# Compressed interaction network with embedding gathers and a dense top tower

A Trainium2 kernel in raw Bass, and a series of changes to it. Each change is traced through the code, then its result is given.

The kernel runs 16 groups of four tiles, with five engine programs ordered only by semaphores. gpsimd gathers embedding rows by indirect DMA, builds the pair products for layer0 from group 1 on and spreads the fields into bdiag. The tensor engine accumulates layer0 in p0, computes ten layer-1 banks per tile in the yb ring and forms gram products in pq. The scalar and vector engines scale the banks, and the vector engine sums them in acc and folds them into x2. After the last group, a second cross layer and three top layers run on high and low halves or on plain fp32 operands.

## The kernel

This version passes the check below. Parts that the changes do not touch are left out, as marked.

~~~python
from contextlib import ExitStack
import concourse.bass as bass
from concourse import mybir
F32 = mybir.dt.float32
F32R = mybir.dt.float32r
I32 = mybir.dt.int32
ALU = mybir.AluOpType
ACT = mybir.ActivationFunctionType
AX = mybir.AxisListType
P = 128
BATCH, FIELDS, DIM, HID = 512, 39, 16, 128
CTX = 16
TOP1, TOP2 = 512, 256
TILE_B = P // DIM
TILES = 4
GROUP_B = TILE_B * TILES
GROUP_N = P * TILES
GROUPS = BATCH // GROUP_B
NT = GROUPS * TILES
QUARTERS = P // GROUP_B
PER_Q = -(-FIELDS // QUARTERS)
SHORT_Q = FIELDS - PER_Q * (QUARTERS - 1)
COLS = QUARTERS * PER_Q
REPS, CHUNKS = 3, 7
ROWS = REPS * FIELDS
LAST_ROWS = 2 * FIELDS
HALF = (FIELDS - 1) // 2
BANK_F = 4
BANKS = -(-FIELDS // BANK_F)
LAST_F = FIELDS - BANK_F * (BANKS - 1)
GRAM = FIELDS + 1
ACT_BANKS = (1, 2, 4, 5, 7, 8, 9)
DVE_BANKS = (0, 3, 6)
N_ACT, N_DVE = len(ACT_BANKS), len(DVE_BANKS)
ACT_RING, DVE_RING = 4, 2
RING = ACT_RING + DVE_RING
N_ACC = 2
BEGINS = DVE_BANKS[0:N_ACC]
PARTS = N_ACC * BANK_F + 1
DVE_ORDER = (("sum before", 8), ("scale", 0), ("sum before", 9), ("scale", 3), ("sum", 1), ("sum", 2),
             ("sum", 4), ("fold before", 0), ("scale", 6), ("sum", 5), ("sum", 7), ("sum", 6))
SUM_ORDER = (1, 2, 4, 5, 7, 6, 8, 9)
N_SUM = len(SUM_ORDER)
GRAM_AT = 3
GRAM_COPY_AT = 4
GATHERS_OF_TILE = (2, 4, 4, 0)
LAYER0_SLOTS = ((0, 4), (0, 9), (1, 4), (1, 8), (2, 4), (2, 9), (3, 4))
HIGH_SLOT = (3, 4)
FIRST_LAYER0_SLOTS = ((1, 8), (2, 0), (2, 2), (2, 5), (2, 8), (3, 1), (3, 4))
FIRST_DIMS_SLOT, FIRST_THREE_SLOT = (0, 9), (2, 3)
NEXT_TURN_SLOT, NEXT_COPY_SLOT = (0, 0), (0, 0)
NEXT_DIMS = 3
# ... lines 53 to 55 left out
LOW_AT = 4
Z0_AT = 6
DIMS_SLOT = (0, 2)
THREE_SLOT = (2, 0)
TURN_SLOT = (2, 6)
COPY_SLOT = (2, 7)
WARM = 24
DIMS_TURN = 7
EARLY = 4
PLAIN = 8
SPLIT_RING = 4
CTX_AT = (0, 32, 64)
CTX_ROWS = CTX_AT[2] + CTX
H1_AT, H2_AT = 0, TOP1 // P
CTX_TURN_SLOT, CTX_COPY_SLOT = (1, 1), (1, 2)
def fields_of(m):
    return BANK_F if m < BANKS - 1 else LAST_F
def tower(nc, dense_ctx, ids, table, bases, W_top1, b_top1, W_top2, b_top2, W_top3,
          W0, b0, W1, b1, W2, b2, out):
    ctx = ExitStack()
    with ctx:
        def sb(name, shape, dt=F32):
            return ctx.enter_context(nc.sbuf_tensor(name, shape, dt))
        def pb(name):
            return ctx.enter_context(nc.psum_tensor(name, [P, 512], F32))
        def sem(name):
            return ctx.enter_context(nc.semaphore(name))
# ... lines 83 to 123 left out
        pairs = late[0:ROWS, :].rearrange("p (c n) -> p c n", c=CHUNKS)
        wt1 = late[:, 0:3 * TOP1].rearrange("p (c n) -> p c n", c=3)
        wt2 = late[:, 3 * TOP1:3 * TOP1 + TOP1 // P * TOP2].rearrange("p (c n) -> p c n", n=TOP2)
        wt1c = late[0:CTX_ROWS, 5 * GROUP_N:6 * GROUP_N]
        wt1h, wt1l = spare[0:3], spare[3:6]
        z1_at, z2_at = (slice(k * BATCH, (k + 1) * BATCH) for k in range(SPLIT_RING - 2, SPLIT_RING))
        zh = [spare[6][:, :], w1h[:, z1_at], w1h[:, z2_at]]
        zl = [spare[7][:, :], w1l[:, z1_at], w1l[:, z2_at]]
        h1 = [gram[:, H1_AT + c, :] for c in range(TOP1 // P)]
        h2 = [gram[:, H2_AT + c, :] for c in range(TOP2 // P)]
        shifted = [flat[:, 13312 + i * TILES * ROWS:13312 + (i + 1) * TILES * ROWS].rearrange("p (t r) -> p t r", t=TILES)
                   for i in range(4)]
        w2h, w2l = w1h, w1l
        gram_h = [b[:, :] for b in x1h] + [w1h[:, i * BATCH:(i + 1) * BATCH] for i in range(SPLIT_RING - 2)]
        gram_l = [b[:, :] for b in x1l] + [w1l[:, i * BATCH:(i + 1) * BATCH] for i in range(SPLIT_RING - 2)]
        x0d = nc.dram_tensor("x0_scratch", [2, 2 * FIELDS, GROUP_N], F32, kind="Internal").ap()
        yb = [pb(f"yb{i}") for i in range(RING)]
# ... lines 141 to 196 left out
        ctx_low = sem("ctx_low")
        z0_biased = sem("z0_biased")
        z_high = sem("z_high")
        z_low = sem("z_low")
        z2_low = sem("z2_low")
        bias_ready = sem("bias_ready")
        h1_done = sem("h1_done")
        h1_ready = sem("h1_ready")
        h2_done = sem("h2_done")
        h2_ready = sem("h2_ready")
        y_done = sem("y_done")
        y_ready = sem("y_ready")
        y_out = sem("y_out")
        def y_bank(t, m):
            if m in ACT_BANKS:
                return ya[(t * N_ACT + ACT_BANKS.index(m)) % ACT_RING]
            return yd[(t * N_DVE + DVE_BANKS.index(m)) % DVE_RING]
        def sums_by(T, m):
            return T * N_SUM + SUM_ORDER.index(m) + 1
        def at_least(T, n):
            return not isinstance(T, int) or T >= n
        W_BANKS = -(-FIELDS // 4)
        W0_BANKS = -(-CHUNKS // 4)
        TURNS = W0_BANKS + W_BANKS + W2_FIRST
        def w2_columns(b0, b1):
            return slice(4 * b0 * HID, min(4 * b1, FIELDS) * HID)
        def w2_piece(b):
            return sum(b >= cut for cut in W2_PIECES[1:])
        def w2_before(T, m):
            return sum(slot < (T, m) for slot in W2_SLOTS)
        def split_weights(b):
            j = PLAIN + 4 * b
            return j * HID, min(j + 4, FIELDS) * HID
        W2_SPLITS = -(-(FIELDS - PLAIN) // 4)
        w2flat = w2t[:, :, :].rearrange("p j h -> p (j h)")
        def samples(eng, g, u, quarters):
            for h in quarters:
                eng.dma_start(embt[u * GROUP_B:(u + 1) * GROUP_B, :, h * PER_Q:(h + 1) * PER_Q],
                              embq[u][h * GROUP_B:(h + 1) * GROUP_B, :, :]).then_inc(embt_in, 16)
        def columns(eng, dst, u, done, tiles):
            for t in tiles:
                b = u * GROUP_B + t * TILE_B
                eng.dma_start(dst[:, t, :], embt[b:b + TILE_B, :, :]).then_inc(done, 16)
        block = ctx.enter_context(nc.Block())
        @block.sync
        def _(sp):
            sp.dma_start(ids_all[:, 0, :], ids[:, 0, :]).then_inc(ids_in, 16)
            sp.dma_start(ids_all[:, 1:GROUPS, :], ids[:, 1:GROUPS, :]).then_inc(ids_rest, 16)
            sp.dma_start(w0raw, W0).then_inc(w0_in, 16)
            sp.dma_start(w1raw, W1).then_inc(w1_in, 16)
            w = w2_columns(W2_PIECES[0], W2_PIECES[1])
            sp.dma_start(w2flat[:, w], W2[:, w]).then_inc(w2_in[0], 16)
            with nc.allow_non_contiguous_dma(reason="a few bias columns"):
                sp.dma_start(wt3[:, :], W_top3.rearrange("(c p) n -> p (c n)", p=P)).then_inc(small_in, 16)
                sp.dma_start(bt1[:, :], b_top1.rearrange("(c p) -> p c", p=P)).then_inc(small_in, 16)
                sp.dma_start(bt2[:, :], b_top2.rearrange("(c p) -> p c", p=P)).then_inc(small_in, 16)
            def store_fields(g, u):
                sp.wait_ge(x0r_ready, g + 1)
                sp.dma_start(x0d[u, :, :], x0r[0:2 * FIELDS, :]).then_inc(x0d_out, 16)
# ... lines 256 to 266 left out
            def early_columns(g, u):
                if at_least(g, 1):
                    sp.wait_ge(x0t3_ready, g)
                    sp.sem_inc(sp_waited, 1)
                sp.wait_ge(embt_in, (g + 1) * (16 * QUARTERS))
                columns(sp, x0a, u, x0a_in, range(TILES))
            def load_w2(h):
                w = w2_columns(W2_PIECES[h], W2_PIECES[h + 1])
                sp.dma_start(w2flat[:, w], W2[:, w]).then_inc(w2_in[h], 16)
# ... lines 276 to 283 left out
            def period(g, u, more=2):
                if more > 0:
                    if at_least(g, 1):
                        sp.wait_ge(act_scaled, g * (TILES * N_ACT))
                        sp.sem_inc(sp_waited, 1)
                        sp.wait_ge(dve_scaled, g * (TILES * N_DVE))
                        sp.sem_inc(sp_waited, 1)
                        sp.wait_ge(bdiag_ready, g * TILES)
                    columns(sp, x0t[1 - u], 1 - u, x0t_in[1 - u], range(TILES))
                if more > 1:
                    prepare(g + 2, u)
# ... lines 295 to 306 left out
            for at in CTX_AT:
                sp.dma_start(dctx[:, :, at:at + CTX], dense_ctx.rearrange("(c p) n -> p c n", p=P)).then_inc(ctx_in, 16)
            period(1, 1)
            with sp.Fori(1, GROUPS // 2 - 1) as it:
                period(it * 2, 0)
                period(it * 2 + 1, 1)
            period(GROUPS - 2, 0, 1)
            sp.wait_ge(l0_done, GROUPS)
            sp.dma_start(wt1, W_top1[0:3 * P, :].rearrange("(c p) n -> p c n", p=P)).then_inc(dense_in, 16)
            sp.wait_ge(late_clear, 1)
            for at in CTX_AT:
                sp.dma_start(wt1c[at:at + CTX, :], W_top1[3 * P:3 * P + CTX, :]).then_inc(dense_in, 16)
            sp.dma_start(wt2, W_top2.rearrange("(c p) n -> p c n", p=P)).then_inc(dense_in, 16)
            sp.wait_ge(y_ready, 1)
            sp.dma_start(out.rearrange("b n -> n b"), yrow).then_inc(y_out, 16)
            sp.wait_ge(y_out, 16)
        @block.gpsimd
        def _(pool):
            def rows_of(g, u):
                pool.tensor_tensor(idx[u][:, 0:SHORT_Q], ids_all[:, g, 0:SHORT_Q] if isinstance(g, int) else
                                   ids_all[:, bass.ds(g, 1), 0:SHORT_Q].rearrange("p g i -> p (g i)"),
                                   base[:, 0:SHORT_Q], ALU.add).then_inc(idx_ready, 1)
                n = (QUARTERS - 1) * GROUP_B
                pool.tensor_tensor(idx[u][0:n, SHORT_Q:PER_Q], ids_all[0:n, g, SHORT_Q:PER_Q] if isinstance(g, int) else
                                   ids_all[0:n, bass.ds(g, 1), SHORT_Q:PER_Q].rearrange("p g i -> p (g i)"),
                                   base[0:n, SHORT_Q:PER_Q], ALU.add).then_inc(idx_ready, 1)
            def gather(u, i):
                n = P if i < SHORT_Q else (QUARTERS - 1) * GROUP_B
                pool.indirect_dma_start(emb[u][0:n, i, :], None, table[:, :],
                                        bass.IndirectOffsetOnAxis(idx[u][0:n, i:i + 1], 0)).then_inc(gathered[u], 16)
# ... lines 337 to 350 left out
            for u in range(2):
                pool.memset(emb[u][:, :, :], 0.0).then_inc(consts, 1)
            pool.memset(dctx[:, :, :], 0.0).then_inc(consts, 1)
            pool.wait_ge(consts, 9)
            pool.wait_ge(ids_in, 16 * 2)
            for u in range(2):
                if u == 1:
                    pool.wait_ge(ids_rest, 16)
                rows_of(u, u)
                pool.wait_ge(idx_ready, 2 * (u + 1))
                for i in range(PER_Q):
                    if u == 1:
                        pool.wait_ge(w_hi, W0_BANKS + W_BANKS - PER_Q + i + 1)
                    gather(u, i)
            pool.wait_ge(embq_ready, 1)
            rows_of(2, 0)
            pool.wait_ge(idx_ready, 2 * 3)
            for i in range(PER_Q):
                if i < CHUNKS:
                    pool.wait_ge(pairs_ready, i + 1)
                gather(0, i)
            def spread(g, t, u):
                T = g * TILES + t
                if t == 0:
                    pool.wait_ge(x0t_in[u], (g + 2 - u) * (8 * TILES))
                if at_least(T, 2):
                    pool.wait_ge(gram_done, T - 1)
                pool.tensor_tensor(bdiag[t % 2][:, :, 0:FIELDS],
                                   mask[:, :, None].to_broadcast([P, TILE_B, FIELDS]),
                                   x0t[u][:, t, None, 0:FIELDS].to_broadcast([P, TILE_B, FIELDS]),
                                   ALU.mult).then_inc(bdiag_ready, 1)
            def pair_chunk(g, c):
                rows = ROWS if c < CHUNKS - 1 else LAST_ROWS
                if c == 0:
                    pool.wait_ge(x0r_ready, g + 1)
                if c in (0, EARLY):
                    pool.wait_ge(rolled_in[c // EARLY], g * (16 * REPS))
                pool.tensor_tensor(pairs[0:rows, c, :], pairs[0:rows, c, :], x0r[0:rows, :],
                                   ALU.mult).then_inc(pairs_ready, 1)
            def period(g, u, after):
                todo = list(range(PER_Q)) if after > 2 else []
                for t in range(TILES):
                    if t == 0 and after > 2:
                        pool.wait_ge(embq_ready, g + 2)
                        rows_of(g + 3, 1 - u)
                        pool.wait_ge(idx_ready, 2 * (g + 4))
                    spread(g, t, u)
                    for i in range(GATHERS_OF_TILE[t]):
                        if todo:
                            gather(1 - u, todo.pop(0))
                    if t == 0 and after > 0:
                        for c in range(EARLY, CHUNKS):
                            pair_chunk(g + 1, c)
                    if t == TILES - 1 and after > 1:
                        for c in range(EARLY):
                            pair_chunk(g + 2, c)
            for c in range(EARLY):
                pair_chunk(1, c)
            period(0, 0, 3)
            with pool.Fori(0, GROUPS // 2 - 2) as it:
                period(it * 2 + 1, 1, 3)
                period(it * 2 + 2, 0, 3)
            period(GROUPS - 3, 1, 2)
            period(GROUPS - 2, 0, 1)
            pool.wait_ge(l0_done, GROUPS)
            pool.memset(wt1c, 0.0).then_inc(late_clear, 1)
            def split_dense(t):
                if t == 0:
                    pool.wait_ge(dense_in, 16 * 5)
                    for c in range(3):
                        pool.tensor_copy(wt1h[c][:, :], wt1[:, c, :]).then_inc(dense_split, 1)
                if t == 1:
                    pool.wait_ge(dense_split, 3)
                    for c in range(3):
                        pool.tensor_tensor(wt1l[c][:, :], wt1[:, c, :], wt1h[c][:, :].bitcast(F32),
                                           ALU.subtract).then_inc(dense_split, 1)
                if t == 2:
                    low = slice(CTX_AT[2], CTX_AT[2] + CTX)
                    pool.wait_ge(late_clear, 1)
                    pool.tensor_copy(ctx_w[:, :], wt1c).then_inc(dense_split, 1)
                    pool.wait_ge(dense_split, 7)
                    pool.tensor_tensor(ctx_w[low, :], wt1c[low, :], ctx_w[low, :].bitcast(F32), ALU.subtract).then_inc(dense_split, 1)
                    pool.wait_ge(dense_split, 8)
            for t in range(TILES):
                spread(GROUPS - 1, t, 1)
                split_dense(t)
            pool.wait_ge(z_high, 1)
            pool.tensor_tensor(zl[0], z0raw[:, :], zh[0].bitcast(F32), ALU.subtract).then_inc(z_low, 1)
            for b in range(W2_SPLITS):
                lo, hi = split_weights(b)
                pool.wait_ge(w2_high, b + 1)
                pool.tensor_tensor(w2l[:, lo:hi], w2flat[:, lo:hi], w2h[:, lo:hi].bitcast(F32),
                                   ALU.subtract).then_inc(w2_low, 1)
            pool.wait_ge(z_high, 2)
            pool.tensor_tensor(zl[1], gram[:, FIELDS, :], zh[1].bitcast(F32), ALU.subtract).then_inc(z_low, 1)
        @block.scalar
        def _(act):
            act.dma_start(base[:, :], bases).then_inc(ids_in, 16)
            act.wait_ge(ids_in, 16 * 2)
            with nc.allow_non_contiguous_dma(reason="a few bias columns"):
                act.dma_start(b0c[:, :], b0.rearrange("(p n) -> p n", n=1)).then_inc(small_in, 16)
                act.dma_start(b2c[:, :], b2.rearrange("(p n) -> p n", n=1)).then_inc(small_in, 16)
            act.dma_start(b1c[:, :], b1.rearrange("(a h) -> a h", a=1).to_broadcast([P, HID])).then_inc(b1_in, 16)
            def copy_weights(n):
                act.wait_ge(w_turned, n + 1)
                if n < W0_BANKS:
                    for i in range(4 * n, min(4 * n + 4, CHUNKS)):
                        rows = ROWS if i < CHUNKS - 1 else LAST_ROWS
                        op = act.activation(w0t[0:rows, i, :], yb[n % RING][0:rows, (i % 4) * HID:(i % 4 + 1) * HID], ACT.Copy)
                    op.then_inc(w_hi, 1)
                else:
                    j = 4 * (n - W0_BANKS)
                    w = min(4, FIELDS - j) * HID
                    act.activation(w1h[:, j * HID:j * HID + w], yb[n % RING][:, 0:w], ACT.Copy).then_inc(w_hi, 1)
            def copy_fields(g):
                act.wait_ge(x0_turned, g + 1)
                if at_least(g, 1):
                    act.wait_ge(pairs_ready, g * CHUNKS)
                act.activation(x0r[:, :], pq[0:ROWS, :], ACT.Copy).then_inc(x0r_ready, 1)
            def dims_outside(g, half_g, u):
                act.wait_ge(gathered[u], (half_g + 1) * (16 * PER_Q))
# ... lines 472 to 482 left out
            def shift_fields(c):
# ... lines 484 to 488 left out
                if c >= len(shifted):
                    act.wait_ge(shifted_turned, c - len(shifted) + 1)
                act.activation(shifted[c % len(shifted)][:, :, 0:reps * FIELDS].rearrange("p t (r j) -> p t r j", r=reps),
                               bass.AP(first.tensor, first.offset, [rows, tiles, [CHUNKS, reps], cols]),
                               ACT.Copy).then_inc(shifted_ready, 1)
            def copy_w2(b):
                w = w2_columns(b, b + 1)
                act.wait_ge(w2_turned, b - W2_FIRST + 1)
                act.activation(w2flat[:, w], pq[:, 0:w.stop - w.start], ACT.Copy).then_inc(w2_back, 1)
            def high_part(g, u):
                act.wait_ge(l0_done, g + 1)
                if at_least(g, 2):
                    act.wait_ge(bank_ready, (g - 1) * (TILES * BANKS))
                act.activation(x1h[u][:, :], p0[:, :], ACT.Identity, bias=b0c[:, :]).then_inc(x1h_ready, 1)
            def copy_gram(T):
                act.wait_ge(gram_done, T + 1)
                act.activation(gram[:, :, bass.ds(T * TILE_B, TILE_B)],
                               pq[:, 0:TILE_B * GRAM].rearrange("p (b c) -> p c b", c=GRAM),
                               ACT.Copy).then_inc(gram_copied, 1)
            def scale(g, t, u, m):
                T = g * TILES + t
# ... lines 510 to 518 left out
            def period(g, half_g, u, more):
                for t in range(TILES):
                    T = g * TILES + t
                    for m in range(BANKS):
                        if m in ACT_BANKS:
                            scale(g, t, u, m)
                        if more > 0 and (t, m) == HIGH_SLOT:
                            high_part(g + 1, 1 - u)
                        first = isinstance(g, int) and g == 0
                        if more > 1 and (t, m) == (FIRST_DIMS_SLOT if first else DIMS_SLOT):
                            dims_outside(g + 2, half_g + 1, u)
                        if first and (t, m) == NEXT_COPY_SLOT:
                            copy_fields(1)
                        if more > 1 and (t, m) == (FIRST_THREE_SLOT if first else THREE_SLOT):
                            three_times(g + 2)
                        for b, (Tb, mb) in enumerate(W2_SLOTS):
                            if isinstance(g, int) and (Tb + (mb + 1) // BANKS, (mb + 1) % BANKS) == (T, m):
                                copy_w2(W2_FIRST + b)
                        if more > 1 and (t, m) == COPY_SLOT:
                            copy_fields(g + 2)
                        if more == 0 and (t, m) == CTX_COPY_SLOT:
                            act.wait_ge(ctx_turned, 1)
                            act.activation(ctx_x[:, :], p0[0:CTX_ROWS, :], ACT.Copy).then_inc(ctx_high, 1)
                        if more == 0 and (t, m) == THREE_SLOT:
                            act.wait_ge(z0_ready, GROUPS)
                            act.activation(z0raw[:, :], z0raw[:, :], ACT.Identity, bias=b0s[:, :]).then_inc(z0_biased, 1)
                        if more == 0 and (t, m) == COPY_SLOT:
                            act.wait_ge(z0_biased, 1)
                            act.activation(zh[0], z0raw[:, :], ACT.Copy).then_inc(z_high, 1)
                        if m == GRAM_COPY_AT and at_least(T, 2):
                            copy_gram(T - 2)
# ... lines 550 to 570 left out
            for u in range(2):
                act.activation(acc[u][:, :, PARTS - 1], b1c[:, :], ACT.Copy).then_inc(bias_ready, 1)
            high_part(0, 0)
            three_times(1)
# ... lines 575 to 581 left out
            def w2_high_part(b):
                lo, hi = split_weights(b)
                if b == 0:
                    act.wait_ge(bank_ready, NT * BANKS)
                act.activation(w2h[:, lo:hi], w2flat[:, lo:hi], ACT.Copy).then_inc(w2_high, 1)
            def gram_high_part(i):
                r = i % SPLIT_RING
                if i == 0:
                    act.wait_ge(gram_copied, NT)
                if i >= SPLIT_RING:
                    act.wait_ge(gram_used, i - SPLIT_RING + 1)
                act.activation(gram_h[r], gram[:, PLAIN + i, :], ACT.Copy).then_inc(gram_high, 1)
            copy_gram(NT - 2)
            for b in range(W2_SPLITS // 2):
                w2_high_part(b)
            copy_gram(NT - 1)
            for i in range(FIELDS - PLAIN):
# ... lines 599 to 601 left out
                if i == 2 * SPLIT_RING:
                    act.activation(zh[1], gram[:, FIELDS, :], ACT.Copy).then_inc(z_high, 1)
            act.wait_ge(z2_done, 1)
            act.activation(zh[2], p0[:, :], ACT.Identity, bias=b2s[:, :]).then_inc(z_high, 1)
            for c in range(TOP1 // P):
                act.wait_ge(h1_done, c + 1)
                act.activation(h1[c], yb[c][:, :], ACT.Relu, bias=bt1[:, c:c + 1]).then_inc(h1_ready, 1)
            for c in range(TOP2 // P):
                act.wait_ge(h2_done, c + 1)
                act.activation(h2[c], yd[c][:, :], ACT.Relu, bias=bt2[:, c:c + 1]).then_inc(h2_ready, 1)
            act.wait_ge(y_done, 1)
            act.activation(yrow, p0[0:1, :], ACT.Copy).then_inc(y_ready, 1)
        @block.vector
        def _(dve):
            dve.wait_ge(w0_in, 16)
            step = FIELDS + 1
            def cut(at, n):
                return w0raw[:, at:at + step * (n - 1) + 1:step]
            for s in range(HALF + 1):
                at = (s % CHUNKS) * ROWS + (s // CHUNKS) * FIELDS
                n = FIELDS - s
                if s == 0:
                    dve.tensor_copy(w0sym[:, at:at + FIELDS], cut(0, FIELDS)).then_inc(w0_sym, 1)
                else:
                    dve.tensor_tensor(w0sym[:, at:at + n], cut(s, n), cut(FIELDS * s, n), ALU.add).then_inc(w0_sym, 1)
                    dve.tensor_tensor(w0sym[:, at + n:at + FIELDS], cut(step * n + s - FIELDS, s),
                                      cut(step * n + FIELDS * (s - FIELDS), s), ALU.add).then_inc(w0_sym, 1)
            def low_weights(n):
                j = 4 * ((n - W0_BANKS) % W_BANKS)
                w = min(4, FIELDS - j) * HID
                dve.wait_ge(w_turned, n + 1)
                if n >= W0_BANKS + W_BANKS:
                    dve.tensor_copy(w2flat[:, j * HID:j * HID + w], yb[n % RING][:, 0:w]).then_inc(w_lo, 1)
                    return
                dve.wait_ge(w_hi, n + 1)
                dve.tensor_tensor(w1l[:, j * HID:j * HID + w], yb[n % RING][:, 0:w],
                                  w1h[:, j * HID:j * HID + w].bitcast(F32), ALU.subtract).then_inc(w_lo, 1)
            def low_part(g, u):
                dve.wait_ge(x1h_ready, g + 1)
                dve.scalar_tensor_tensor(out=x1l[u][:, :], in0=p0[:, :], scalar=b0c[:, :],
                                         in1=x1h[u][:, :].bitcast(F32), op0=ALU.add,
                                         op1=ALU.subtract).then_inc(x1l_ready, 1)
            def sum_dims(g):
                dve.wait_ge(l0_done, g + 1)
                dve.tensor_reduce(z0raw[:, bass.ds(g * GROUP_B, GROUP_B)],
                                  p0[:, :].rearrange("p (b d) -> p b d", d=DIM), AX.X,
                                  ALU.add).then_inc(z0_ready, 1)
            def parts(y, n):
                return y[:, 0:n * HID].rearrange("p (j h) -> p h j", h=HID)
            def scale(g, t, u, m):
                T = g * TILES + t
                if t == 0 and m == DVE_BANKS[0]:
                    dve.wait_ge(x0t_in[u], (g + 2 - u) * (8 * TILES))
                dve.wait_ge(bank_ready, T * BANKS + m + 1)
                y = y_bank(t, m)
                if m in BEGINS:
                    if m == BEGINS[0] and at_least(T, 2):
                        dve.wait_ge(x2_ready, T - 1)
                    at = BANK_F * BEGINS.index(m)
                    dve.tensor_tensor(acc[t % 2][:, :, at:at + BANK_F], parts(y, BANK_F),
                                      x0t[u][:, t, None, BANK_F * m:BANK_F * (m + 1)].to_broadcast([P, HID, BANK_F]),
                                      ALU.mult).then_inc(dve_scaled, 1)
                    return
                y = y[:, :].rearrange("p (j h) -> p j h", h=HID)
                dve.tensor_tensor(y, y, x0t[u][:, t, BANK_F * m:BANK_F * (m + 1), None].to_broadcast([P, BANK_F, HID]),
                                  ALU.mult).then_inc(dve_scaled, 1)
            def add_bank(T, t, m):
                n = fields_of(m)
                k = SUM_ORDER.index(m)
                if k < N_ACC:
                    dve.wait_ge(dve_scaled, T * N_DVE + k + 1)
                else:
                    dve.wait_ge(summed, sums_by(T, m) - N_ACC)
                if m in ACT_BANKS:
                    dve.wait_ge(act_scaled, T * N_ACT + ACT_BANKS.index(m) + 1)
                else:
                    dve.wait_ge(dve_scaled, T * N_DVE + DVE_BANKS.index(m) + 1)
                at = BANK_F * (k % N_ACC)
                part = acc[t % 2][:, :, at:at + n]
                dve.tensor_tensor(part, part, parts(y_bank(t, m), n), ALU.add).then_inc(summed, 1)
            def fold(T, t):
                dve.wait_ge(summed, (T + 1) * N_SUM)
                if at_least(T, 2):
                    dve.wait_ge(gram_done, T - 1)
                dve.tensor_reduce(x2[t % 2][:, :], acc[t % 2][:, :, :], AX.X, ALU.add).then_inc(x2_ready, 1)
            def period(g, u, more):
                for t in range(TILES):
                    T = g * TILES + t
                    for kind, m in DVE_ORDER:
                        if kind == "scale":
                            scale(g, t, u, m)
                        elif kind == "sum":
                            add_bank(T, t, m)
                        elif at_least(T, 1):
                            if kind == "sum before":
                                add_bank(T - 1, (t + TILES - 1) % TILES, m)
                            else:
                                fold(T - 1, (t + TILES - 1) % TILES)
                        if more and t == TILES - 1 and (kind, m) == ("sum", LOW_AT):
                            low_part(g + 1, 1 - u)
                        if more and t == TILES - 1 and (kind, m) == ("sum", Z0_AT):
                            sum_dims(g + 1)
                        if not more and t == 1 and (kind, m) == ("sum", LOW_AT):
                            low = slice(CTX_AT[1], CTX_AT[1] + CTX)
                            dve.wait_ge(ctx_high, 1)
                            dve.tensor_tensor(ctx_x[low, :], p0[low, :], ctx_x[low, :].bitcast(F32),
                                              ALU.subtract).then_inc(ctx_low, 1)
            for n in range(W0_BANKS, TURNS):
                low_weights(n)
            dve.wait_ge(x0r_ready, 1)
            for c in range(CHUNKS):
                rows = ROWS if c < CHUNKS - 1 else LAST_ROWS
                dve.wait_ge(shifted_turned, c + 1)
                dve.tensor_tensor(pairs[0:rows, c, :], yb[(TURNS + c) % RING][0:rows, :], x0r[0:rows, :],
                                  ALU.mult).then_inc(pairs_ready, 1)
            low_part(0, 0)
            sum_dims(0)
# ... lines 719 to 730 left out
            for i in range(FIELDS - PLAIN):
                r = i % SPLIT_RING
                if i >= SPLIT_RING:
                    dve.wait_ge(gram_used, i - SPLIT_RING + 1)
                dve.wait_ge(gram_high, i + 1)
                dve.tensor_tensor(gram_l[r], gram[:, PLAIN + i, :], gram_h[r].bitcast(F32),
                                  ALU.subtract).then_inc(gram_low, 1)
            dve.wait_ge(z_high, 3)
            dve.scalar_tensor_tensor(out=zl[2], in0=p0[:, :], scalar=b2s[:, :], in1=zh[2].bitcast(F32),
                                     op0=ALU.add, op1=ALU.subtract).then_inc(z2_low, 1)
        @block.tensor
        def _(pe):
            pe.wait_ge(consts, 9)
            pe.wait_ge(w0_sym, 2 * HALF + 1)
            def wait_bank(n):
                if n < W0_BANKS + RING:
                    if n >= RING:
                        pe.wait_ge(w_hi, n - RING + 1)
                else:
                    pe.wait_ge(w_lo, n - RING - W0_BANKS + 1)
            def turn_weights(n):
                if n >= RING:
# ... lines 753 to 769 left out
            def turn_fields(g):
                pe.wait_ge(x0t3_ready, g + 1)
                if at_least(g, 1):
                    pe.wait_ge(x0r_ready, g)
                if at_least(g, 2):
                    pe.wait_ge(gram_copied, (g - 1) * TILES - 3)
                if isinstance(g, int) and g in (2, 3) and w2_before((g - 2) * TILES + TURN_SLOT[0], TURN_SLOT[1]):
                    pe.wait_ge(w2_back, w2_before((g - 2) * TILES + TURN_SLOT[0], TURN_SLOT[1]))
                for t in range(TILES):
                    op = pe.transpose(pq[0:ROWS, t * P:(t + 1) * P], x0t3[:, t, :], ident[:, :])
                op.then_inc(x0_turned, 1)
            def turn_shifted(c):
                rows = ROWS if c < CHUNKS - 1 else LAST_ROWS
                y = yb[(TURNS + c) % RING]
                pe.wait_ge(shifted_ready, c + 1)
                if c < RING:
                    pe.wait_ge(w_lo, TURNS + c - RING - W0_BANKS + 1)
                else:
                    pe.wait_ge(pairs_ready, c - RING + 1)
                for t in range(TILES):
                    op = pe.transpose(y[0:rows, t * P:(t + 1) * P], shifted[c % len(shifted)][:, t, 0:rows], ident[:, :])
                op.then_inc(shifted_turned, 1)
# ... lines 792 to 800 left out
            def layer0(g, c):
                if c == 0 and at_least(g, 1):
                    pe.wait_ge(x1h_ready, g)
                    pe.wait_ge(x1l_ready, g)
                    pe.wait_ge(z0_ready, g)
                rows = ROWS if c < CHUNKS - 1 else LAST_ROWS
                pe.wait_ge(pairs_ready, g * CHUNKS + c + 1)
                op = pe.matmul(p0[:, :], w0t[0:rows, c, :], pairs[0:rows, c, :],
                               start=(c == 0), stop=(c == CHUNKS - 1))
                if c == CHUNKS - 1:
                    op.then_inc(l0_done, 1)
            def gram_product(T, p, turned):
                pe.wait_ge(x2_ready, T + 1)
                pe.wait_ge(bdiag_ready, T + 1)
                if at_least(T, 1):
                    pe.wait_ge(gram_copied, T)
                pe.wait_ge(x0r_ready, turned)
                pe.matmul(pq[:, 0:TILE_B * GRAM], x2[p][:, :], bdiag[p][:, :, :].rearrange("p b c -> p (b c)"),
                          start=True, stop=True).then_inc(gram_done, 1)
            def bank_free(T, m):
                if m in BEGINS:
                    pe.wait_ge(dve_scaled, T * N_DVE + BEGINS.index(m) + 1)
                else:
                    pe.wait_ge(summed, sums_by(T, m))
            def layer1_bank(g, t, u, m, low=None):
                T = g * TILES + t
                of, ring = (ACT_BANKS, ACT_RING) if m in ACT_BANKS else (DVE_BANKS, DVE_RING)
                k = of.index(m)
                if k >= ring:
                    bank_free(T, of[k - ring])
                elif at_least(T, 1):
                    bank_free(T - 1, of[k - ring])
                y = y_bank(t, m)
                w = fields_of(m) * HID
                at = BANK_F * m * HID
                cols = slice(t * P, (t + 1) * P)
                hi, lo = x1h[u][:, cols], x1l[u][:, cols]
                pe.matmul(y[:, 0:w], hi, w1h[:, at:at + w], start=True, stop=False)
                pe.matmul(y[:, 0:w], hi, w1l[:, at:at + w], start=False, stop=False)
                if low is not None:
                    pe.wait_ge(x1l_ready, low)
                pe.matmul(y[:, 0:w], lo, w1h[:, at:at + w], start=False,
                          stop=True).then_inc(bank_ready, 1)
            def period(g, u, more):
                pe.wait_ge(x1h_ready, g + 1)
                for t in range(TILES):
                    T = g * TILES + t
                    for m in range(BANKS):
                        layer1_bank(g, t, u, m, g + 1 if (t, m) == (0, 0) else None)
                        if m == GRAM_AT and isinstance(T, int) and T < 2 * TILES and w2_before(T, m):
                            pe.wait_ge(w2_back, w2_before(T, m))
                        if m == GRAM_AT and at_least(T, 2):
                            gram_product(T - 2, t % 2, GROUPS if more < 2 else g + 2 if t < 3 else g + 3)
                        if (t, m) == TURN_SLOT and more > 1:
                            turn_fields(g + 2)
                        if (t, m) == CTX_TURN_SLOT and more == 0:
                            pe.wait_ge(ctx_in, 16 * 3)
                            pe.wait_ge(z0_ready, GROUPS)
                            for c in range(BATCH // P):
                                op = pe.transpose(p0[0:CTX_ROWS, c * P:(c + 1) * P], dctx[:, c, :], ident[:, :])
                            op.then_inc(ctx_turned, 1)
                        first = isinstance(g, int) and g == 0
                        if first and (t, m) == NEXT_TURN_SLOT:
                            turn_fields(1)
                        slots = FIRST_LAYER0_SLOTS if first else LAYER0_SLOTS
                        if (t, m) in slots and more > 0:
                            layer0(g + 1, slots.index((t, m)))
                        if isinstance(g, int) and (T, m) in W2_SLOTS:
                            turn_w2(T, m, W2_FIRST + W2_SLOTS.index((T, m)))
            for n in range(TURNS):
                turn_weights(n)
            for i in range(WARM):
                pe.transpose(p0[:, 0:P], ident[:, :], ident[:, :])
            pe.wait_ge(w_hi, W0_BANKS)
            turn_fields(0)
            turn_shifted(0)
            turn_shifted(1)
            for c in range(CHUNKS):
                layer0(0, c)
                if c + 2 < CHUNKS:
                    turn_shifted(c + 2)
            pe.wait_ge(w_hi, W0_BANKS + W_BANKS)
            pe.wait_ge(w_lo, TURNS - W0_BANKS)
            period(0, 0, 2)
            period(1, 1, 2)
            with pe.Fori(1, GROUPS // 2 - 1) as it:
                period(it * 2, 0, 2)
                period(it * 2 + 1, 1, 2)
            period(GROUPS - 2, 0, 1)
            period(GROUPS - 1, 1, 0)
            gram_product(NT - 2, 0, GROUPS)
            def layer2_plain(h):
                cols = slice(h * BATCH // 2, (h + 1) * BATCH // 2)
                for j in range(PLAIN):
                    pe.matmul(p0[:, cols], w2t[:, j, :], gram[:, j, cols], start=(h == 0 and j == 0), stop=False)
            pe.wait_ge(ctx_low, 1)
            pe.wait_ge(gram_copied, NT // 2)
            layer2_plain(0)
            gram_product(NT - 1, 1, GROUPS)
            pe.wait_ge(gram_copied, NT)
            layer2_plain(1)
            for i in range(FIELDS - PLAIN):
                r, j = i % SPLIT_RING, PLAIN + i
                w = slice(j * HID, (j + 1) * HID)
                pe.wait_ge(w2_high, i // 4 + 1)
                pe.wait_ge(gram_high, i + 1)
                pe.matmul(p0[:, :], w2h[:, w], gram_h[r], start=False, stop=False)
                pe.wait_ge(w2_low, i // 4 + 1)
                pe.matmul(p0[:, :], w2l[:, w], gram_h[r], start=False, stop=False)
                pe.wait_ge(gram_low, i + 1)
                op = pe.matmul(p0[:, :], w2h[:, w], gram_l[r], start=False, stop=(j == FIELDS - 1))
                op.then_inc(z2_done if j == FIELDS - 1 else gram_used, 1)
            pe.wait_ge(z_high, 2)
            pe.wait_ge(dense_split, 8)
            pe.wait_ge(ctx_low, 1)
            pe.wait_ge(summed, NT * N_SUM)
            for c in range(TOP1 // P):
                cols = slice(c * P, (c + 1) * P)
                for k in range(2):
                    pe.matmul(yb[c][:, :], wt1h[k][:, cols], zh[k], start=(k == 0), stop=False)
                    pe.matmul(yb[c][:, :], wt1l[k][:, cols], zh[k], start=False, stop=False)
                    pe.wait_ge(z_low, k + 1)
                    pe.matmul(yb[c][:, :], wt1h[k][:, cols], zl[k], start=False, stop=False)
                pe.matmul(yb[c][:, :], ctx_w[:, cols], ctx_x[:, :], start=False, stop=False)
            pe.wait_ge(z_high, 3)
            for c in range(TOP1 // P):
                cols = slice(c * P, (c + 1) * P)
                pe.matmul(yb[c][:, :], wt1h[2][:, cols], zh[2], start=False, stop=False)
                pe.matmul(yb[c][:, :], wt1l[2][:, cols], zh[2], start=False, stop=False)
            pe.wait_ge(z2_low, 1)
            pe.wait_ge(dense_in, 16 * 5)
            for c in range(TOP1 // P):
                pe.matmul(yb[c][:, :], wt1h[2][:, c * P:(c + 1) * P], zl[2], start=False,
                          stop=True).then_inc(h1_done, 1)
            for c in range(TOP1 // P):
                pe.wait_ge(h1_ready, c + 1)
                for o in range(TOP2 // P):
                    op = pe.matmul(yd[o][:, :], wt2[:, c, o * P:(o + 1) * P], h1[c],
                                   start=(c == 0), stop=(c == TOP1 // P - 1))
                    if c == TOP1 // P - 1:
                        op.then_inc(h2_done, 1)
            for c in range(TOP2 // P):
                pe.wait_ge(h2_ready, c + 1)
                op = pe.matmul(p0[0:1, :], wt3[:, c:c + 1], h2[c], start=(c == 0), stop=(c == TOP2 // P - 1))
            op.then_inc(y_done, 1)
_REST = ["W_top1", "b_top1", "W_top2", "b_top2", "W_top3", "L0_rec_W0", "L0_rec_b0",
         "L0_rec_W1", "L0_rec_b1", "L0_rec_W2", "L0_rec_b2"]
def kernel(**inputs):
# ... lines 949 to 966 left out
    for name in ["dense_ctx", "ids", "table", "bases"] + _REST:
        a = _np.ascontiguousarray(laid[name] if name in laid else inputs[name])
        arrays[f"in_{name}_dram"] = a
        aps[name] = nc.dram_tensor(f"in_{name}_dram", a.shape, _mybir.dt.from_np(a.dtype),
                                   kind="ExternalInput").ap()
    out = nc.dram_tensor("out_0_dram", (BATCH, 1), _mybir.dt.float32, kind="ExternalOutput").ap()
# ... lines 973 to 976 left out
~~~

## The check

Each version is built for the chip and then run in the instruction-level simulator with its race detector on. The run must end, and the outputs must be finite and agree with the reference within bounds. A version can fail by a data race (a PSUM bank conflict among them), a semaphore race, a deadlock, NaN or inf, wrong values, a read of memory that it has not written, or a refusal by the build. The simulator fills memory that was never written with NaN and refuses most reads of bytes that still belong to an earlier tile.

## Change 1, to the kernel above

~~~diff
--- before.py
+++ after.py
@@ -62,6 +62,8 @@
 WARM = 24
 DIMS_TURN = 7
 EARLY = 4
+HALVED = (4, 5, 6)
+HALF_RING = 3
 PLAIN = 8
 SPLIT_RING = 4
 CTX_AT = (0, 32, 64)
@@ -127,6 +129,8 @@
         wt1c = late[0:CTX_ROWS, 5 * GROUP_N:6 * GROUP_N]
         wt1h, wt1l = spare[0:3], spare[3:6]
         z1_at, z2_at = (slice(k * BATCH, (k + 1) * BATCH) for k in range(SPLIT_RING - 2, SPLIT_RING))
+        pair_h, pair_l = spare[0:HALF_RING], spare[HALF_RING:2 * HALF_RING]
+        w0h, w0l = (spare[i][0:ROWS, 0:len(HALVED) * HID] for i in (6, 7))
         zh = [spare[6][:, :], w1h[:, z1_at], w1h[:, z2_at]]
         zl = [spare[7][:, :], w1l[:, z1_at], w1l[:, z2_at]]
         h1 = [gram[:, H1_AT + c, :] for c in range(TOP1 // P)]
@@ -200,6 +204,10 @@
         z_low = sem("z_low")
         z2_low = sem("z2_low")
         bias_ready = sem("bias_ready")
+        w0_split = sem("w0_split")
+        pair_high = sem("pair_high")
+        pair_low = sem("pair_low")
+        half_used = sem("half_used")
         h1_done = sem("h1_done")
         h1_ready = sem("h1_ready")
         h2_done = sem("h2_done")
@@ -385,8 +393,22 @@
                     pool.wait_ge(x0r_ready, g + 1)
                 if c in (0, EARLY):
                     pool.wait_ge(rolled_in[c // EARLY], g * (16 * REPS))
+                if c not in HALVED or not at_least(g, 2):
+                    pool.tensor_tensor(pairs[0:rows, c, :], pairs[0:rows, c, :], x0r[0:rows, :],
+                                       ALU.mult).then_inc(pairs_ready, 1)
+                    return
+                k = HALVED.index(c)
+                r = k % HALF_RING
+                if k >= HALF_RING:
+                    pool.wait_ge(half_used, (g - 2) * (len(HALVED) - HALF_RING) + k - HALF_RING + 1)
+                pool.tensor_tensor(pair_h[r][0:rows, :], pairs[0:rows, c, :], x0r[0:rows, :],
+                                   ALU.mult).then_inc(pair_high, 1)
                 pool.tensor_tensor(pairs[0:rows, c, :], pairs[0:rows, c, :], x0r[0:rows, :],
                                    ALU.mult).then_inc(pairs_ready, 1)
+                pool.wait_ge(pair_high, (g - 2) * len(HALVED) + k + 1)
+                pool.wait_ge(pairs_ready, g * CHUNKS + c + 1)
+                pool.tensor_tensor(pair_l[r][0:rows, :], pairs[0:rows, c, :], pair_h[r][0:rows, :].bitcast(F32),
+                                   ALU.subtract).then_inc(pair_low, 1)
             def period(g, u, after):
                 todo = list(range(PER_Q)) if after > 2 else []
                 for t in range(TILES):
@@ -404,6 +426,13 @@
                     if t == TILES - 1 and after > 1:
                         for c in range(EARLY):
                             pair_chunk(g + 2, c)
+            pool.wait_ge(w_hi, W0_BANKS)
+            for rows, c0, c1 in ((ROWS, HALVED[0], CHUNKS - 1), (LAST_ROWS, CHUNKS - 1, CHUNKS)):
+                of = w0t[0:rows, c0:c1, :].rearrange("p c h -> p (c h)")
+                w = slice((c0 - HALVED[0]) * HID, (c1 - HALVED[0]) * HID)
+                pool.tensor_copy(w0h[0:rows, w], of).then_inc(w0_split, 1)
+                pool.wait_ge(w0_split, 1 if rows == ROWS else 3)
+                pool.tensor_tensor(w0l[0:rows, w], of, w0h[0:rows, w].bitcast(F32), ALU.subtract).then_inc(w0_split, 1)
             for c in range(EARLY):
                 pair_chunk(1, c)
             period(0, 0, 3)
@@ -804,6 +833,19 @@
                     pe.wait_ge(x1l_ready, g)
                     pe.wait_ge(z0_ready, g)
                 rows = ROWS if c < CHUNKS - 1 else LAST_ROWS
+                if c in HALVED and at_least(g, 2):
+                    k = HALVED.index(c)
+                    r = k % HALF_RING
+                    w = slice(k * HID, (k + 1) * HID)
+                    pe.wait_ge(pair_low, (g - 2) * len(HALVED) + k + 1)
+                    pe.matmul(p0[:, :], w0h[0:rows, w], pair_h[r][0:rows, :], start=False, stop=False)
+                    pe.matmul(p0[:, :], w0l[0:rows, w], pair_h[r][0:rows, :], start=False, stop=False)
+                    op = pe.matmul(p0[:, :], w0h[0:rows, w], pair_l[r][0:rows, :], start=False, stop=(c == CHUNKS - 1))
+                    if c == CHUNKS - 1:
+                        op.then_inc(l0_done, 1)
+                    elif k < len(HALVED) - HALF_RING:
+                        op.then_inc(half_used, 1)
+                    return
                 pe.wait_ge(pairs_ready, g * CHUNKS + c + 1)
                 op = pe.matmul(p0[:, :], w0t[0:rows, c, :], pairs[0:rows, c, :],
                                start=(c == 0), stop=(c == CHUNKS - 1))
@@ -882,6 +924,7 @@
             pe.wait_ge(w_hi, W0_BANKS + W_BANKS)
             pe.wait_ge(w_lo, TURNS - W0_BANKS)
             period(0, 0, 2)
+            pe.wait_ge(w0_split, 4)
             period(1, 1, 2)
             with pe.Fori(1, GROUPS // 2 - 1) as it:
                 period(it * 2, 0, 2)
~~~

From group 2 on, pair chunks 4 to 6 and their w0t weights are split into high and low halves held in spare, and layer0 multiplies those halves. Two things are to be checked: whether pair_h and pair_l are rewritten only after layer0 of the previous group has read them, and whether every other user of spare, such as wt1h and zh[0], keeps clear while the halves live.

`HALF_RING` is 3 and `HALVED` names three chunks, so chunk c always uses slot c - 4 and the wait on half_used is never issued. gpsimd rewrites the slots for group g+1 in period(g), after spread(g, 0, u), where T = 4g and `pool.wait_ge(gram_done, T - 1)` runs. Count 4g - 1 comes from gram_product(4g - 2), issued at tile 0, bank 3 of the tensor engine's period(g). layer0(g, 6) was issued earlier, at slot (3, 4) of period(g - 1). The Trainium skill, "TensorE: Matmul & The Clock Gate", states that matmuls complete in program order, so group g has been read.

wt1h and wt1l are written after `pool.wait_ge(dense_in, 16 * 5)`, and sync issues those loads after `sp.wait_ge(l0_done, GROUPS)`. zh[0] follows z0_biased, which follows z0_ready 16, and sum_dims raises that only after l0_done 16. zl[0] follows z_high. All layer0 reads of spare have therefore ended. w0h and w0l are written once, and `pe.wait_ge(w0_split, 4)` counts all four writes.

Verdict: it passes the check.

Result: the version passed the check.

## Change 2, to the kernel above

~~~diff
--- before.py
+++ after.py
@@ -131,6 +131,11 @@
         zl = [spare[7][:, :], w1l[:, z1_at], w1l[:, z2_at]]
         h1 = [gram[:, H1_AT + c, :] for c in range(TOP1 // P)]
         h2 = [gram[:, H2_AT + c, :] for c in range(TOP2 // P)]
+        wt2f = late[:, 3 * TOP1:3 * TOP1 + TOP1 // P * TOP2]
+        WT2_AT, H1_HALF_AT = 16 * HID, 24 * HID
+        wt2_h, wt2_l = (w[:, WT2_AT:WT2_AT + TOP1 // P * TOP2] for w in (w1h, w1l))
+        h1_h, h1_l = ([b[:, :] for b in x] + [w[:, H1_HALF_AT + i * BATCH:H1_HALF_AT + (i + 1) * BATCH] for i in range(2)]
+                      for x, w in ((x1h, w1h), (x1l, w1l)))
         shifted = [flat[:, 13312 + i * TILES * ROWS:13312 + (i + 1) * TILES * ROWS].rearrange("p (t r) -> p t r", t=TILES)
                    for i in range(4)]
         w2h, w2l = w1h, w1l
@@ -201,7 +206,10 @@
         z2_low = sem("z2_low")
         bias_ready = sem("bias_ready")
         h1_done = sem("h1_done")
-        h1_ready = sem("h1_ready")
+        wt2_split = sem("wt2_split")
+        h1_high = sem("h1_high")
+        h1_full = sem("h1_full")
+        h1_low = sem("h1_low")
         h2_done = sem("h2_done")
         h2_ready = sem("h2_ready")
         y_done = sem("y_done")
@@ -443,6 +451,14 @@
                                    ALU.subtract).then_inc(w2_low, 1)
             pool.wait_ge(z_high, 2)
             pool.tensor_tensor(zl[1], gram[:, FIELDS, :], zh[1].bitcast(F32), ALU.subtract).then_inc(z_low, 1)
+            halves = [slice(i * TOP1, (i + 1) * TOP1) for i in range(TOP2 // P)]
+            pool.wait_ge(gram_low, FIELDS - PLAIN)
+            pool.wait_ge(gram_used, 16)
+            for w in halves:
+                pool.tensor_copy(wt2_h[:, w], wt2f[:, w]).then_inc(wt2_split, 1)
+            pool.wait_ge(wt2_split, 2)
+            for w in halves:
+                pool.tensor_tensor(wt2_l[:, w], wt2f[:, w], wt2_h[:, w].bitcast(F32), ALU.subtract).then_inc(wt2_split, 1)
         @block.scalar
         def _(act):
             act.dma_start(base[:, :], bases).then_inc(ids_in, 16)
@@ -605,7 +621,7 @@
             act.activation(zh[2], p0[:, :], ACT.Identity, bias=b2s[:, :]).then_inc(z_high, 1)
             for c in range(TOP1 // P):
                 act.wait_ge(h1_done, c + 1)
-                act.activation(h1[c], yb[c][:, :], ACT.Relu, bias=bt1[:, c:c + 1]).then_inc(h1_ready, 1)
+                act.activation(h1_h[c], yb[c][:, :], ACT.Relu, bias=bt1[:, c:c + 1]).then_inc(h1_high, 1)
             for c in range(TOP2 // P):
                 act.wait_ge(h2_done, c + 1)
                 act.activation(h2[c], yd[c][:, :], ACT.Relu, bias=bt2[:, c:c + 1]).then_inc(h2_ready, 1)
@@ -738,6 +754,11 @@
             dve.wait_ge(z_high, 3)
             dve.scalar_tensor_tensor(out=zl[2], in0=p0[:, :], scalar=b2s[:, :], in1=zh[2].bitcast(F32),
                                      op0=ALU.add, op1=ALU.subtract).then_inc(z2_low, 1)
+            for c in range(TOP1 // P):
+                dve.wait_ge(h1_high, c + 1)
+                dve.tensor_scalar(h1[c], yb[c][:, :], bt1[:, c:c + 1], 0.0, ALU.add, ALU.max).then_inc(h1_full, 1)
+                dve.wait_ge(h1_full, c + 1)
+                dve.tensor_tensor(h1_l[c], h1[c], h1_h[c].bitcast(F32), ALU.subtract).then_inc(h1_low, 1)
         @block.tensor
         def _(pe):
             pe.wait_ge(consts, 9)
@@ -896,7 +917,20 @@
             pe.wait_ge(ctx_low, 1)
             pe.wait_ge(gram_copied, NT // 2)
             layer2_plain(0)
+            def first_terms(c):
+                cols = slice(c * P, (c + 1) * P)
+                pe.matmul(yb[c][:, :], wt1h[0][:, cols], zh[0], start=True, stop=False)
+                pe.matmul(yb[c][:, :], wt1l[0][:, cols], zh[0], start=False, stop=False)
+                pe.matmul(yb[c][:, :], wt1h[0][:, cols], zl[0], start=False, stop=False)
+                pe.matmul(yb[c][:, :], ctx_w[:, cols], ctx_x[:, :], start=False, stop=False)
+            pe.wait_ge(z_high, 1)
+            pe.wait_ge(z_low, 1)
+            pe.wait_ge(dense_split, 8)
+            pe.wait_ge(summed, NT * N_SUM)
+            first_terms(0)
             gram_product(NT - 1, 1, GROUPS)
+            for c in range(1, TOP1 // P):
+                first_terms(c)
             pe.wait_ge(gram_copied, NT)
             layer2_plain(1)
             for i in range(FIELDS - PLAIN):
@@ -911,17 +945,12 @@
                 op = pe.matmul(p0[:, :], w2h[:, w], gram_l[r], start=False, stop=(j == FIELDS - 1))
                 op.then_inc(z2_done if j == FIELDS - 1 else gram_used, 1)
             pe.wait_ge(z_high, 2)
-            pe.wait_ge(dense_split, 8)
-            pe.wait_ge(ctx_low, 1)
-            pe.wait_ge(summed, NT * N_SUM)
+            pe.wait_ge(z_low, 2)
             for c in range(TOP1 // P):
                 cols = slice(c * P, (c + 1) * P)
-                for k in range(2):
-                    pe.matmul(yb[c][:, :], wt1h[k][:, cols], zh[k], start=(k == 0), stop=False)
-                    pe.matmul(yb[c][:, :], wt1l[k][:, cols], zh[k], start=False, stop=False)
-                    pe.wait_ge(z_low, k + 1)
-                    pe.matmul(yb[c][:, :], wt1h[k][:, cols], zl[k], start=False, stop=False)
-                pe.matmul(yb[c][:, :], ctx_w[:, cols], ctx_x[:, :], start=False, stop=False)
+                pe.matmul(yb[c][:, :], wt1h[1][:, cols], zh[1], start=False, stop=False)
+                pe.matmul(yb[c][:, :], wt1l[1][:, cols], zh[1], start=False, stop=False)
+                pe.matmul(yb[c][:, :], wt1h[1][:, cols], zl[1], start=False, stop=False)
             pe.wait_ge(z_high, 3)
             for c in range(TOP1 // P):
                 cols = slice(c * P, (c + 1) * P)
@@ -932,11 +961,18 @@
             for c in range(TOP1 // P):
                 pe.matmul(yb[c][:, :], wt1h[2][:, c * P:(c + 1) * P], zl[2], start=False,
                           stop=True).then_inc(h1_done, 1)
+            pe.wait_ge(wt2_split, 4)
             for c in range(TOP1 // P):
-                pe.wait_ge(h1_ready, c + 1)
+                pe.wait_ge(h1_high, c + 1)
                 for o in range(TOP2 // P):
-                    op = pe.matmul(yd[o][:, :], wt2[:, c, o * P:(o + 1) * P], h1[c],
-                                   start=(c == 0), stop=(c == TOP1 // P - 1))
+                    w = slice(c * TOP2 + o * P, c * TOP2 + (o + 1) * P)
+                    pe.matmul(yd[o][:, :], wt2_h[:, w], h1_h[c], start=(c == 0), stop=False)
+                    pe.matmul(yd[o][:, :], wt2_l[:, w], h1_h[c], start=False, stop=False)
+            for c in range(TOP1 // P):
+                pe.wait_ge(h1_low, c + 1)
+                for o in range(TOP2 // P):
+                    op = pe.matmul(yd[o][:, :], wt2_h[:, c * TOP2 + o * P:c * TOP2 + (o + 1) * P], h1_l[c],
+                                   start=False, stop=(c == TOP1 // P - 1))
                     if c == TOP1 // P - 1:
                         op.then_inc(h2_done, 1)
             for c in range(TOP2 // P):
~~~

The second top layer now multiplies high and low halves of wt2 and h1, stored in w1h, w1l, x1h and x1l, and part of the first top layer moves earlier as first_terms. Two things are to be checked: whether wt2_h and wt2_l overwrite only columns of w2h and w2l already read, and whether first_terms finds its operands written and its yb banks free.

`WT2_AT` is 16 * 128 = 2048, and wt2_h and wt2_l are 1024 columns wide, so they cover columns 2048 to 3071 of w1h and w1l. w2h and w2l keep field j at j * 128, so these are fields 16 to 23, read in trips i = 8 to 15. The third matmul of every trip but the last raises gram_used, after the two that precede it. `pool.wait_ge(gram_used, 16)` therefore closes trips 0 to 15, ending with j = 23. z2_at ends at 2048 and the h1 halves begin at 3072, so no other range is touched.

first_terms reads wt1h[0], wt1l[0] and ctx_w, covered by dense_split at 3 + 3 + 2 = 8. z_high 1 covers zh[0], z_low 1 covers zl[0], and `pe.wait_ge(ctx_low, 1)` covers ctx_x. Banks 0 and 3 of a tile are last read by scale, whose dve_scaled counts the tile's first two sums wait for, the other eight are last read by add_bank, and `pe.wait_ge(summed, NT * N_SUM)` waits for all 512 sums. Later, `dve.wait_ge(h1_high, c + 1)` puts the vector engine's read of yb[c] behind the scalar engine's.

Verdict: it passes the check.

Result: the version passed the check.

## Change 3, on top of change 1

~~~diff
--- before.py
+++ after.py
@@ -924,7 +924,7 @@
             pe.wait_ge(w_hi, W0_BANKS + W_BANKS)
             pe.wait_ge(w_lo, TURNS - W0_BANKS)
             period(0, 0, 2)
-            pe.wait_ge(w0_split, 4)
+            pe.wait_ge(w0_split, 2)
             period(1, 1, 2)
             with pe.Fori(1, GROUPS // 2 - 1) as it:
                 period(it * 2, 0, 2)
~~~

The tensor engine's wait on w0_split before period(1, 1, 2) drops from 4 to 2. Two things are to be checked: whether the last chunk's columns of w0h and w0l are ordered before the layer0 matmuls that read them, and whether a w0_split count of 2 means that the columns for chunks 4 and 5 are complete.

The last chunk's halves are written by the second trip of gpsimd's split loop, and its subtraction is the fourth w0_split increment. layer0(2, 6) waits for pair_low 3, and layer0(2, 4) already waits for pair_low 1. Those increments sit on gpsimd subtractions in pair_chunk, which follow the split loop in gpsimd's program. The Trainium skill, "GPSIMD Engine Reference", states that a core starts instruction N+1 when it has finished its share of N, and that completion needs all eight cores with their writes landed. A completed pair_low subtraction therefore leaves no share of the fourth split unfinished, and pair_low orders the last chunk's columns.

The first trip takes `HALVED[0]` = 4 up to chunk 5, so w spans columns 0 to 255 over 117 rows. Its copy raises w0_split to 1, gpsimd waits for 1, and its subtraction raises it to 2. The second trip's copy stands behind that subtraction on every core, so it cannot supply the second count. Count 2 means that both halves for chunks 4 and 5 are complete.

Verdict: it passes the check.

Result: the version passed the check.

## Change 4, on top of change 2

~~~diff
--- before.py
+++ after.py
@@ -755,9 +755,10 @@
             dve.scalar_tensor_tensor(out=zl[2], in0=p0[:, :], scalar=b2s[:, :], in1=zh[2].bitcast(F32),
                                      op0=ALU.add, op1=ALU.subtract).then_inc(z2_low, 1)
             for c in range(TOP1 // P):
-                dve.wait_ge(h1_high, c + 1)
+                dve.wait_ge(h1_done, c + 1)
                 dve.tensor_scalar(h1[c], yb[c][:, :], bt1[:, c:c + 1], 0.0, ALU.add, ALU.max).then_inc(h1_full, 1)
                 dve.wait_ge(h1_full, c + 1)
+                dve.wait_ge(h1_high, c + 1)
                 dve.tensor_tensor(h1_l[c], h1[c], h1_h[c].bitcast(F32), ALU.subtract).then_inc(h1_low, 1)
         @block.tensor
         def _(pe):
~~~

The vector engine's tensor_scalar into h1[c] now waits for h1_done instead of h1_high, and the wait on h1_high moves to just before the subtraction into h1_l[c]. Two things are to be checked: whether the scalar and vector engines may both read yb[c] without an ordering between them, and whether h1_h[c] and h1[c] are both complete when the subtraction reads them.

The scalar engine executes `act.wait_ge(h1_done, c + 1)` and then reads yb[c] to write h1_h[c]. The vector engine now executes `dve.wait_ge(h1_done, c + 1)` and reads the same yb[c] to write h1[c]. For c = 0 the tensor engine raises h1_done only after z_high 3 and z2_low 1, so both engines have finished their zh[2] and zl[2] work. One increment releases both reads, and no semaphore passes between the two engines from that increment to the reads.

yb[c] is one bank, 512 fp32 values on 128 partitions, so both reads cover all four quadrants. The Trainium skill, "PSUM — Partial Sum Buffer", states that two engines on one bank and quadrant at once collide, reads against reads included, and that colliding reads mostly return wrong data.

The subtraction itself is ordered: `dve.wait_ge(h1_full, c + 1)` covers h1[c] and the moved wait on h1_high covers h1_h[c]. That wait comes after the tensor_scalar, so it cannot order the two reads of yb[0].

Verdict: it fails with a data race.

Result: the version failed with a data race.

~~~text
PsumBankConflict: PSUM bank conflict (core 0): Activation READ(yb0) and the earlier DVE READ(yb0) both use PSUM bank 0, partitions 0-31, and nothing orders them: the earlier instruction is DVE instruction #895 and engine Activation is only synchronized with DVE instructions through #894. Two engines may not access one 2048-byte PSUM bank within the same 32-partition quadrant at the same time, reads included and whether or not their bytes overlap (here partitions 0-127 on DVE and 0-127 on Activation): the bank is one single-ported RAM per partition and the hardware does not arbitrate. On trn2 the NEFF runs to completion and NRT reports TRAINIUM_NC_ERROR_TYPE_PSUM_COLLISION (NRT_EXEC_COMPLETED_WITH_ERR, code 1004), a colliding read can return corrupted data and a colliding Activation or DVE write is mostly dropped; measured for every pairing of a PE write, an Activation read or write and a DVE read or write in one block, clean across quadrants and across banks. Order the two with a semaphore wait, or put them on different banks. (neuron-cc's scheduler fences such pairs, in a pass concourse does not run; Tile serializes the accesses to each PSUM bank.)
[cut]
~~~

## Change 5, to the kernel above

~~~diff
--- before.py
+++ after.py
@@ -896,7 +896,20 @@
             pe.wait_ge(ctx_low, 1)
             pe.wait_ge(gram_copied, NT // 2)
             layer2_plain(0)
+            def first_terms(c):
+                cols = slice(c * P, (c + 1) * P)
+                pe.matmul(yb[c][:, :], wt1h[0][:, cols], zh[0], start=True, stop=False)
+                pe.matmul(yb[c][:, :], wt1l[0][:, cols], zh[0], start=False, stop=False)
+                pe.matmul(yb[c][:, :], wt1h[0][:, cols], zl[0], start=False, stop=False)
+                pe.matmul(yb[c][:, :], ctx_w[:, cols], ctx_x[:, :], start=False, stop=False)
+            pe.wait_ge(z_high, 1)
+            pe.wait_ge(z_low, 1)
+            pe.wait_ge(dense_split, 8)
+            pe.wait_ge(summed, NT * N_SUM)
+            first_terms(0)
             gram_product(NT - 1, 1, GROUPS)
+            for c in range(1, TOP1 // P):
+                first_terms(c)
             pe.wait_ge(gram_copied, NT)
             layer2_plain(1)
             for i in range(FIELDS - PLAIN):
@@ -911,17 +924,12 @@
                 op = pe.matmul(p0[:, :], w2h[:, w], gram_l[r], start=False, stop=(j == FIELDS - 1))
                 op.then_inc(z2_done if j == FIELDS - 1 else gram_used, 1)
             pe.wait_ge(z_high, 2)
-            pe.wait_ge(dense_split, 8)
-            pe.wait_ge(ctx_low, 1)
-            pe.wait_ge(summed, NT * N_SUM)
+            pe.wait_ge(z_low, 2)
             for c in range(TOP1 // P):
                 cols = slice(c * P, (c + 1) * P)
-                for k in range(2):
-                    pe.matmul(yb[c][:, :], wt1h[k][:, cols], zh[k], start=(k == 0), stop=False)
-                    pe.matmul(yb[c][:, :], wt1l[k][:, cols], zh[k], start=False, stop=False)
-                    pe.wait_ge(z_low, k + 1)
-                    pe.matmul(yb[c][:, :], wt1h[k][:, cols], zl[k], start=False, stop=False)
-                pe.matmul(yb[c][:, :], ctx_w[:, cols], ctx_x[:, :], start=False, stop=False)
+                pe.matmul(yb[c][:, :], wt1h[1][:, cols], zh[1], start=False, stop=False)
+                pe.matmul(yb[c][:, :], wt1l[1][:, cols], zh[1], start=False, stop=False)
+                pe.matmul(yb[c][:, :], wt1h[1][:, cols], zl[1], start=False, stop=False)
             pe.wait_ge(z_high, 3)
             for c in range(TOP1 // P):
                 cols = slice(c * P, (c + 1) * P)
~~~

The first and context terms of the first top layer move into first_terms, issued around gram_product(NT - 1, 1, GROUPS), while the second terms stay after the second cross layer. Two things are to be checked: whether every wait before first_terms(0) can be met without that gram_product, and whether each yb[c] is free when first_terms starts it and keeps its partial sum until the later terms.

z_high 1 is raised at slot (2, 7) of the scalar engine's last period, behind z0_ready 16. z_low 1 follows spread(GROUPS - 1, 3, 1), where T = 63 needs gram_done 62. That count comes from gram_product(61), issued inside the tensor engine's last period. dense_split reaches 8 in that gpsimd loop, at t = 0 to 2. For summed 512, add_bank waits only on dve_scaled, act_scaled and summed. gram_product(63) itself waits for x2_ready 64, and fold(63) raises that only after summed (63 + 1) * 8 = 512. No wait ahead of first_terms(0) depends on that product.

The ten banks of tile 63 end with the sums: `SUM_ORDER` names eight, and banks 0 and 3 are read by scale, whose dve_scaled counts the tile's first two sums wait for. Summed 512 therefore leaves no reader or writer on any yb bank. After start=True in first_terms, gram_product writes pq and the second cross layer writes p0. The later terms use start=False on yb[c], so each partial sum stays in its bank.

Verdict: it passes the check.

Result: the version passed the check.

## Change 6, on top of change 3

~~~diff
--- before.py
+++ after.py
@@ -426,13 +426,11 @@
                     if t == TILES - 1 and after > 1:
                         for c in range(EARLY):
                             pair_chunk(g + 2, c)
+            halved = w0t[:, HALVED[0]:HALVED[-1] + 1, :].rearrange("p c h -> p (c h)")
             pool.wait_ge(w_hi, W0_BANKS)
-            for rows, c0, c1 in ((ROWS, HALVED[0], CHUNKS - 1), (LAST_ROWS, CHUNKS - 1, CHUNKS)):
-                of = w0t[0:rows, c0:c1, :].rearrange("p c h -> p (c h)")
-                w = slice((c0 - HALVED[0]) * HID, (c1 - HALVED[0]) * HID)
-                pool.tensor_copy(w0h[0:rows, w], of).then_inc(w0_split, 1)
-                pool.wait_ge(w0_split, 1 if rows == ROWS else 3)
-                pool.tensor_tensor(w0l[0:rows, w], of, w0h[0:rows, w].bitcast(F32), ALU.subtract).then_inc(w0_split, 1)
+            pool.tensor_copy(w0h, halved).then_inc(w0_split, 1)
+            pool.wait_ge(w0_split, 1)
+            pool.tensor_tensor(w0l, halved, w0h.bitcast(F32), ALU.subtract).then_inc(w0_split, 1)
             for c in range(EARLY):
                 pair_chunk(1, c)
             period(0, 0, 3)
~~~

The two row-limited splits of w0t into w0h and w0l become one copy and one subtraction over all rows of the three halved chunks. Two things are to be checked: whether w0_split reaching 2 covers both w0h and w0l before layer0 reads them, and whether every element of w0t that halved covers has been written by then.

The new code has two increments: the copy into w0h raises w0_split to 1, gpsimd waits for 1, and the subtraction into w0l raises it to 2. The tensor engine executes `pe.wait_ge(w0_split, 2)` before period(1, 1, 2), the first period that multiplies these halves. Both are ordered before layer0 reads them.

halved takes every partition of chunks 4 to 6 of w0t, and its destination w0h has `ROWS` = 117 rows. The printed writer of w0t is copy_weights, with `rows = ROWS if i < CHUNKS - 1 else LAST_ROWS`. For i = 6 that is 78 rows, so rows 78 to 116 of chunk 6 receive nothing. `pool.wait_ge(w_hi, W0_BANKS)` waits for both weight banks, but no count adds rows that no activation writes.

`pool.tensor_copy(w0h, halved)` is the first instruction to read those 39 rows. layer0 for chunk 6 uses only rows 0 to 77, so a chip would merely copy unused bytes. The check nevertheless forbids a `tensor_copy` to read memory that was never written.

Verdict: it reads memory that it has not written, or goes out of bounds.

Result: the version read memory that it had not written, or went out of bounds.

~~~text
RuntimeError: Attempt to read data for sbuf tensor w0t (id: 27) accessed memory that's partially uninitialized
~~~

## Change 7, on top of change 5

~~~diff
--- before.py
+++ after.py
@@ -654,11 +654,10 @@
                     dve.wait_ge(x0t_in[u], (g + 2 - u) * (8 * TILES))
                 dve.wait_ge(bank_ready, T * BANKS + m + 1)
                 y = y_bank(t, m)
-                if m in BEGINS:
-                    if m == BEGINS[0] and at_least(T, 2):
+                if m == DVE_BANKS[0]:
+                    if at_least(T, 2):
                         dve.wait_ge(x2_ready, T - 1)
-                    at = BANK_F * BEGINS.index(m)
-                    dve.tensor_tensor(acc[t % 2][:, :, at:at + BANK_F], parts(y, BANK_F),
+                    dve.tensor_tensor(acc[t % 2][:, :, 0:BANK_F], parts(y, BANK_F),
                                       x0t[u][:, t, None, BANK_F * m:BANK_F * (m + 1)].to_broadcast([P, HID, BANK_F]),
                                       ALU.mult).then_inc(dve_scaled, 1)
                     return
@@ -667,17 +666,15 @@
                                   ALU.mult).then_inc(dve_scaled, 1)
             def add_bank(T, t, m):
                 n = fields_of(m)
-                k = SUM_ORDER.index(m)
-                if k < N_ACC:
-                    dve.wait_ge(dve_scaled, T * N_DVE + k + 1)
+                if m == SUM_ORDER[0]:
+                    dve.wait_ge(dve_scaled, T * N_DVE + 1)
                 else:
-                    dve.wait_ge(summed, sums_by(T, m) - N_ACC)
+                    dve.wait_ge(summed, sums_by(T, m) - 1)
                 if m in ACT_BANKS:
                     dve.wait_ge(act_scaled, T * N_ACT + ACT_BANKS.index(m) + 1)
                 else:
                     dve.wait_ge(dve_scaled, T * N_DVE + DVE_BANKS.index(m) + 1)
-                at = BANK_F * (k % N_ACC)
-                part = acc[t % 2][:, :, at:at + n]
+                part = acc[t % 2][:, :, 0:n]
                 dve.tensor_tensor(part, part, parts(y_bank(t, m), n), ALU.add).then_inc(summed, 1)
             def fold(T, t):
                 dve.wait_ge(summed, (T + 1) * N_SUM)
~~~

Only the first DVE bank now starts a sum in acc, the other DVE banks are scaled in place, and add_bank adds each bank it takes into columns 0 to BANK_F - 1. Two things are to be checked: whether every column of acc that fold reduces holds a value meant for that tile, and whether the products of all ten banks are added to acc before bank_free releases the bank.

`PARTS = N_ACC * BANK_F + 1` is still 2 * 4 + 1 = 9, and the scalar engine puts the bias in column 8 of each acc. fold reduces `acc[t % 2][:, :, :]`, all nine columns. Bank 0's product now fills columns 0 to 3, and add_bank writes 0:n with n of 4 or 3. No writer is left for columns 4 to 7. In tile 1 `DVE_ORDER` reaches ("fold before", 0), and fold(0) passes its wait for summed 8 once tile 0's eight sums are done. It then reads four columns of acc[0] that were never written.

The second place is also broken. Bank 3 is still in `BEGINS`, so bank_free releases it at dve_scaled T * 3 + 2. That now marks only the scaling in place. `SUM_ORDER` does not contain 3, so add_bank never adds its products and four fields are lost from every tile. The check would see that loss only in the final outputs, while fold(0) runs in the second tile and stops the version there.

Verdict: it reads memory that it has not written, or goes out of bounds.

Result: the version read memory that it had not written, or went out of bounds.

~~~text
RuntimeError: Attempt to read data for sbuf tensor acc0 (id: 32) accessed memory that's partially uninitialized
~~~
